# A change to a kernel

A Trainium2 kernel in raw Bass. Each change is traced through the code before it is run; then its result is given, and at the end why.

## The inputs

From the reference program:

~~~python
kernel_name = 'mk_decoder_postln_d1_seqx_r8_9449c5'
~~~

The reference program's inputs, by name, type and shape:

~~~text
x: float32 [32, 64, 128]
ctx_1024: float32 [32, 64, 128]
mask_BxS2_bf1: bool [32, 64]
L0_attn_beta: float32 [16]
L0_attn_Wq: float32 [128, 128]
L0_attn_bq: float32 [128]
L0_attn_Wk: float32 [128, 128]
L0_attn_bk: float32 [128]
L0_attn_Wv: float32 [128, 128]
L0_attn_bv: float32 [128]
L0_attn_Wo: float32 [128, 128]
L0_attn_bo: float32 [128]
L0_xattn_W_q: float32 [128, 128]
L0_xattn_W_kv: float32 [128, 256]
L0_xattn_W_c: float32 [128, 128]
L0_ffn_w_gate: float32 [128, 8]
L0_ffn_c_fc: float32 [8, 128, 384]
L0_ffn_c_proj: float32 [8, 192, 128]
~~~

## The kernel

This version passes the check below. Parts that the changes do not touch are left out, as marked.

~~~python
from contextlib import ExitStack
import numpy as np
import concourse.bass as bass
from concourse import mybir
ALU = mybir.AluOpType
ACT = mybir.ActivationFunctionType
AX = mybir.AxisListType
F32 = mybir.dt.float32
BF16 = mybir.dt.bfloat16
U32 = mybir.dt.uint32
U8 = mybir.dt.uint8
S, B, C = 32, 64, 128
N = S * B
H, D = 16, 8
T = 128
NT = N // T
CT = 4
CH = CT * T
NC = N // CH
# ... lines 20 to 27 left out
UW = UT * T
E, K2, CAP = 8, 2, 512
F = 192
FR = F - 128
ROW = C + 2
EPS = 1e-5
# ... lines 34 to 42 stand in the diff
HEAD_MAJOR = (8 * (P_ // 64) + P_ % 8) * D + (P_ % 64) // 8
def constants():
    k = np.zeros((128, K_COLS), np.float32)
    k[:, K_ID:K_ID + 128] = np.eye(128)
    k[:, K_TRI:K_TRI + 128] = np.triu(np.ones((128, 128)), 1)
    s = np.arange(S)
    k[:, K_CAUSAL:K_CAUSAL + S] = (s[None, :] >= (np.arange(128) % S)[:, None])
    w = (1.0 / np.float32(10000.0) ** (np.arange(1, D + 1, 2, dtype=np.float32) / np.float32(D))).astype(np.float32)
    d = HEAD_MAJOR % D
    angle = np.arange(1, B + 1, dtype=np.float32)[None, :] * w[d // 2][:, None]
    sign = np.where(d % 2 == 0, -1.0, 1.0)[:, None]
    scale = 1.0 / np.sqrt(np.float64(D))
    k[:, K_COSQ:K_COSQ + B] = np.cos(angle) * scale
    k[:, K_SINQ:K_SINQ + B] = np.sin(angle) * sign * scale
# ... lines 57 to 63 stand in the diff
        part = bits.view(np.float32)[0]
        for p in (r, 64 + r):
            k[p, K_COEF:K_COEF + 3] = (1.0, part, -part)
        rest -= np.float64(part)
    assert rest == 0
    k[:, K_COEF + 3] = EPS
    k[:, K_SLOT:K_SLOT + J] = (P_[:, None] % 8 == np.arange(J)[None, :])
    k[:, K_NEG:K_NEG + H] = -1.0 * (P_[:, None] % H == np.arange(H)[None, :])
    dest = (np.arange(NT)[None, :, None] * T + np.arange(T)[:, None, None] + N * np.arange(K2)[None, None, :])
    blank = np.zeros((128, ROW), np.float32)
    blank.view(np.uint32)[:, C] = int(UNUSED)
    return k, dest.astype(np.uint32).reshape(128, NT * K2), blank
def decoder_layer(nc, xT_d, ctxT_d, mask_d, maskT_d, cols_d, w1_d, w2_d, wg_d, fc_d, proj_d, const_d, dest_d, blank_d, out):
    with ExitStack() as ctx:
        def sb(name, shape, dt=F32):
            return ctx.enter_context(nc.sbuf_tensor(name, shape, dt))
        def sem(name):
            return ctx.enter_context(nc.semaphore(name))
        slots_d = nc.dram_tensor("slots_d", (E * CAP, ROW), F32, kind="Internal").ap()
        picks_d = nc.dram_tensor("picks_d", (K2 * N, C), F32, kind="Internal").ap()
# ... lines 84 to 88 left out
        wg = sb("wg", [128, E])
        fc = sb("fc", [128, E, 2 * F])
        pj0 = sb("pj0", [128, E, C])
        pj1 = sb("pj1", [128, E, C])
        cst = sb("cst", [128, K_COLS])
# ... lines 94 to 96 left out
        dest = sb("dest", [128, NT, K2], U32)
        blank = sb("blank", [128, ROW])
        tri = sb("tri", [128, 128], BF16)
        ones = sb("ones", [128, 128], BF16)
# ... lines 101 to 113 left out
        x2T = sb("x2T", [128, CH])
# ... lines 115 to 117 left out
        stats = sb("stats", [128, 3 * NT, 6])
        mv = sb("mv", [128, 3 * NT, 2])
# ... lines 120 to 140 left out
        xrow = early[:, 0:NT * K2 * ROW].rearrange("p (t k n) -> p t k n", t=NT, k=K2)
# ... lines 142 to 148 left out
        ys = [wflat[:, YB + e * CT * C:YB + (e + 1) * CT * C].rearrange("p (j n) -> p j n", j=CT) for e in range(YS)]
        xeT = [ra[:, 0, :], ra[:, 1, :]]
        sil = [soft[:, 2 * i:2 * i + 2, :] for i in range(2)]
        hid = [work[:, 2 * i:2 * i + 2, :] for i in range(2)]
        vflat = VB[:, :, :, :, :].rearrange("p a x g v -> p (a x g v)")
        Y = [vflat[:, k * NT * C:(k + 1) * NT * C].rearrange("p (t c) -> p t c", c=C) for k in range(2)]
        Z = vflat[:, 2 * NT * C:3 * NT * C].rearrange("p (t c) -> p t c", c=C)
        R = vflat[:, 3 * NT * C:4 * NT * C].rearrange("p (t c) -> p t c", c=C)
        gl = sb("gl", [128, CT, E])
# ... lines 158 to 171 stand in the diff
        PB = ctx.enter_context(nc.psum_tensor("PB", [128, 2, 512], F32))
        P4, P5, P6, P7 = (ctx.enter_context(nc.psum_tensor(f"P{i}", [128, 512], F32))[:, :] for i in (4, 5, 6, 7))
        PS2 = [PA, PB]
        ld_x = [sem(f"ld_x{c}") for c in range(NC)]
        ld_wqk, ld_wvo, ld_cst, ld_cols = sem("ld_wqk"), sem("ld_wvo"), sem("ld_cst"), sem("ld_cols")
        ld_ctx, ld_w2, ld_mask, ld_mcol, ld_dest, ld_blank = (
            sem(n) for n in ("ld_ctx", "ld_w2", "ld_mask", "ld_mcol", "ld_dest", "ld_blank"))
        ld_wg, ld_fc, ld_pj, init_d = sem("ld_wg"), sem("ld_fc"), sem("ld_pj"), sem("init_d")
        z_wide = [sem(f"z_wide{i}") for i in range(2)]
        z_vb = [sem(f"z_vb{i}") for i in range(2)]
        z_pj, vn_ones, ones_ready = sem("z_pj"), sem("vn_ones"), sem("ones_ready")
        pe_bias, bias_ready, sc_ready, xb_ready = sem("pe_bias"), sem("bias_ready"), sem("sc_ready"), sem("xb_ready")
        rows_ready, mcol_ready = sem("rows_ready"), sem("mcol_ready")
        act_chain, dve_chain, pool_chain = sem("act_chain"), sem("dve_chain"), sem("pool_chain")
        widened_pool = sem("widened_pool")
        widened = [sem(f"widened{i}") for i in range(2)]
        pe_qk, pe_v, pe_s1, pe_pv1, pe_out1, pe_t1 = (sem(n) for n in ("pe_qk", "pe_v", "pe_s1", "pe_pv1", "pe_out1", "pe_t1"))
        sp_abs, sp_lin, sp_exp, sp_ln, sp_w, sp_done = (sem(n) for n in ("sp_abs", "sp_lin", "sp_exp", "sp_ln", "sp_w", "sp_done"))
        v_copied = sem("v_copied")
        vb1_in = [sem(f"vb1_in{i}") for i in range(2)]
        vb2_in = [sem(f"vb2_in{i}") for i in range(2)]
        p1_ready, rden1, o_norm1, o_ready1 = sem("p1_ready"), sem("rden1"), sem("o_norm1"), sem("o_ready1")
        mv1, r01, shift1, norm1, x1T_ready = sem("mv1"), sem("r01"), sem("shift1"), sem("norm1"), sem("x1T_ready")
        pe_k, k_evac, k_done, pe_q, q_evac, q_done, pe_q0, q0_mul, q0_done = (
            sem(n) for n in ("pe_k", "k_evac", "k_done", "pe_q", "q_evac", "q_done", "pe_q0", "q0_mul", "q0_done"))
        pe_s2, max_ready, pe_sub, exp_done, pt_ready, pe_pv2 = (
# ... lines 198 to 205 stand in the diff
            sem(n) for n in ("pe_te", "xeT_ready", "pe_h", "sil_ready", "hid_ready", "pe_y", "ys_ready"))
        picked = [sem(f"picked{e}") for e in range(E)]
        y_in = [sem(f"y_in{c}") for c in range(NC)]
        mv3, r03, shift3, norm3, last_half = sem("mv3"), sem("r03"), sem("shift3"), sem("norm3"), sem("last_half")
        y_sum, stored = sem("y_sum"), sem("stored")
        def col(a, b=None):
            return cst[:, a:(a + 1 if b is None else b)]
        ident = cst[:, K_ID:K_ID + 128]
# ... lines 214 to 223 stand in the diff
        def table(key_col):
            return cst[:, None, key_col:key_col + B].to_broadcast([128, CH // B, B])
        def by_s(ap):
# ... lines 227 to 238 stand in the diff
                                            bounds_check=E * CAP - 1, oob_is_err=False).then_inc(scattered, 16)
        def expert_psum(e):
            if e % 2:
                return PB[:, 0, :], PB[:, 1, :], P5[:, :]
            return PA[:, 0, :], PA[:, 1, :], P6[:, :]
        block = ctx.enter_context(nc.Block())
        @block.sync
        def _(sp):
# ... lines 247 to 252 left out
            def widen(w):
# ... lines 254 to 260 left out
                elif w < NC + 2:
# ... lines 262 to 266 left out
            def place1(c):
                sp.wait_ge(v_copied, c + 1)
# ... lines 269 to 276 left out
            def place2(c):
                b = (c + 1) % 2
                sp.wait_ge(v_copied, NC + c + 1)
# ... lines 280 to 306 left out
            sp.wait_ge(scattered, 16 * NT * K2)
            for e in range(E):
                sp.dma_start(et[e][:, :, :], slots_d[e * CAP:(e + 1) * CAP, :].rearrange("(p j) n -> p j n", j=CT)).then_inc(et_in[e], 16)
            for e in range(E):
                sp.wait_ge(picked[e], 16 * CT)
            for c in range(NC):
                for k in range(K2):
                    sp.dma_start(Y[k][:, c * CT:(c + 1) * CT, :],
                                 picks_d[k * N + c * CH:k * N + (c + 1) * CH, :].rearrange("(t p) n -> p t n", p=T)).then_inc(y_in[c], 16)
# ... lines 316 to 325 left out
        def _(pool):
            chain = [0]
            def link(ins):
                chain[0] += 1
                ins.then_inc(pool_chain, 1)
                pool.wait_ge(pool_chain, chain[0])
            def softplus_rest(c, r):
# ... lines 333 to 336 left out
                pool.tensor_tensor(wbuf[n], ebuf[n], wbuf[n], ALU.add).then_inc(sp_w, 1)
            def rope_sum(s, cos, sin, dst):
                pool.tensor_tensor(by_s(ra[:, s, :]), by_s(ra[:, s, :]), table(cos), ALU.mult)
                link(pool.tensor_tensor(by_s(rb[:, s, :]), by_s(rb[:, s, :]), table(sin), ALU.mult))
                return pool.tensor_tensor(dst, ra[:, s, :], rb[:, s, :], ALU.add)
# ... lines 342 to 346 left out
            def rope_q(c):
                pool.wait_ge(q_evac, 2 * c)
# ... lines 349 to 363 left out
            pool.tensor_scalar(nrow[:, :], mask8, col(K_COEF + 2), col(K_COEF + 1), ALU.mult, ALU.add).then_inc(rows_ready, 1)
            pool.wait_ge(ld_mcol, 16)
            pool.tensor_scalar(mcol[:, :], mcol8[:, :], 1.0, 0.0, ALU.mult, ALU.add).then_inc(mcol_ready, 1)
            for c in range(NC):
                rope_k(c)
            rope_q(1)
            rope_q(2)
            for b in range(2):
# ... lines 372 to 379 stand in the diff
                    pool.indirect_dma_start(out=picks_d, out_offset=bass.IndirectOffsetOnAxis(ap=et[e][:, j, C:C + 1].bitcast(U32), axis=0),
                                            in_=ys[e % YS][:, j, :], in_offset=None,
                                            bounds_check=K2 * N - 1, oob_is_err=False).then_inc(picked[e], 16)
            for c in range(NC):
                pool.wait_ge(y_in[c], 32)
                pool.tensor_tensor(Z[:, c * CT:(c + 1) * CT, :], Y[0][:, c * CT:(c + 1) * CT, :], Y[1][:, c * CT:(c + 1) * CT, :], ALU.add).then_inc(y_sum, 1)
        @block.scalar
        def _(act):
            chain = [0]
            def link(ins):
                chain[0] += 1
                ins.then_inc(act_chain, 1)
                act.wait_ge(act_chain, chain[0])
            act.dma_start(cols[:, :], cols_d).then_inc(ld_cols, 16)
            act.dma_start(cst[:, :], const_d).then_inc(ld_cst, 16)
            act.preload_act_table_set("natural_log_exp_and_others")
            act.wait_ge(ld_cols, 16)
            link(act.activation(scol[:, 3:4], cols[:, 0:1], ACT.Exp, scale=-1.0))
            link(act.mul(scol[:, 0:1], scol[:, 3:4], float(D) ** -0.5))
# ... lines 399 to 401 left out
            def softplus(c, r):
# ... lines 403 to 407 left out
                act.activation(xlin[n], QK_BANK[n], ACT.Identity, scale=scol[:, 0:1], bias=scol[:, 1 + r:2 + r]).then_inc(sp_lin, 1)
                if n == 0:
                    act.wait_ge(pe_bias, 1)
                    act.activation(obias[:, :], PB[:, 1, 0:1], ACT.Identity, bias=cols[:, 3:4]).then_inc(bias_ready, 1)
                act.wait_ge(sp_abs, n + 1)
                act.activation(ebuf[n], ebuf[n], ACT.Exp, scale=-1.0).then_inc(sp_exp, 1)
                act.wait_ge(sp_exp, n + 1)
                act.activation(lbuf[n], ebuf[n], ACT.Ln, bias=1.0).then_inc(sp_ln, 1)
            def v_copy(n, bank):
# ... lines 417 to 423 left out
                act.copy(vn[:, n % 2, :, :, 0:D], bank[:, :].rearrange("p (i h d) -> p i h d", i=CT, h=H)).then_inc(v_copied, 1)
            def norm1_start(u):
# ... lines 426 to 429 left out
                act.activation(r0[:, a:b], lnv[:, a:b], ACT.Exp, scale=-0.5).then_inc(r01, 1)
# ... lines 431 to 439 left out
            def x1T_copy(u):
# ... lines 441 to 445 left out
                act.copy(dst, P6[:, 0:UW].rearrange("p (b s) -> p b s", s=S)).then_inc(x1T_ready, 1)
            def k_copy(c, half):
# ... lines 448 to 452 left out
                act.copy((ra, rb)[half][:, c % 2, :], (P6 if c == 0 else P7)[:, :]).then_inc(k_evac, 1)
            def q_copy(c, half):
# ... lines 455 to 459 left out
                act.copy((ra, rb)[half][:, (c + 1) % 2, :], P6[:, :]).then_inc(q_evac, 1)
# ... lines 461 to 464 left out
            act.dma_start(mask8, mask_d.to_broadcast([128, N])).then_inc(ld_mask, 16)
# ... lines 466 to 473 left out
            act.dma_start(dest[:, :, :], dest_d.rearrange("p (t k) -> p t k", k=K2)).then_inc(ld_dest, 16)
            for k in range(2, NU + 5):
# ... lines 476 to 496 left out
                if k == 5:
                    act.wait_ge(ld_blank, 16)
                    act.dma_start(slots_d.rearrange("(p j) n -> p j n", p=128),
                                  blank[:, None, :].to_broadcast([128, E * CAP // 128, ROW])).then_inc(init_d, 16)
                if k == 6:
                    act.dma_start(picks_d.rearrange("(p j) n -> p j n", p=128),
                                  blank[:, None, 0:C].to_broadcast([128, K2 * N // 128, C])).then_inc(init_d, 16)
            def exp2(t):
                act.wait_ge(pe_sub, t + 1)
                if t == 0:
                    act.wait_ge(mcol_ready, 1)
                if t >= 2:
# ... lines 509 to 536 stand in the diff
                for c in due(k, 1):
                    if c + 1 < NC:
                        q_copy(c + 1, 1)
                for c in due(k, 3):
                    if c < 2:
# ... lines 542 to 553 stand in the diff
                    act.dma_start(wg[:, :], wg_d).then_inc(ld_wg, 16)
                if k == 8:
                    for b in range(2):
                        act.wait_ge(widened[b], widened_count(NC + b))
                    act.dma_start(pj1[64:128, :, :], proj_d[:, 128:F, :].rearrange("e p n -> p e n")).then_inc(ld_pj, 16)
# ... lines 559 to 562 left out
            def xeT_copy(e):
# ... lines 564 to 566 left out
                act.copy(xeT[e % 2], P4[:, :]).then_inc(xeT_ready, 1)
# ... lines 568 to 574 left out
            def weigh(e):
# ... lines 576 to 578 left out
                for j in range(CT):
                    act.activation(ys[e % YS][:, j, :], P7[:, j * C:(j + 1) * C], ACT.Copy,
                                   scale=et[e][:, j, C + 1:C + 2]).then_inc(ys_ready, 1)
# ... lines 582 to 591 left out
            for c in range(NC + 1):
                if c < NC:
# ... lines 594 to 596 left out
                    act.activation(r0[:, a:b], lnv[:, a:b], ACT.Exp, scale=-0.5).then_inc(r03, 1)
# ... lines 598 to 603 left out
        def _(pe):
            def project_qk(n):
# ... lines 606 to 611 left out
                if n == 7:
                    pe.wait_ge(v_copied, 2)
# ... lines 614 to 684 left out
            def project_k(c, half):
# ... lines 686 to 689 left out
                elif c == 1 and half == 0:
                    pe.wait_ge(v_copied, NC)
                else:
                    pe.wait_ge(k_evac, 2 * c + half)
                pe.matmul((P6 if c == 0 else P7)[:, :], w2[:, 2 + half, :], ctxT[:, c * CH:(c + 1) * CH], start=True, stop=True).then_inc(pe_k, 1)
# ... lines 695 to 702 left out
            pe.wait_ge(v_copied, 1)
            project_v(1, P7)
            project_qk(6)
            for k in range(NU + 4):
# ... lines 707 to 722 left out
                if k == 4:
                    pe.wait_ge(v_copied, 3)
# ... lines 725 to 730 left out
                if k == NU + 1:
                    pe.wait_ge(v_copied, NC + 1)
# ... lines 733 to 735 left out
            def project_q0(hf):
# ... lines 737 to 739 left out
                else:
                    pe.wait_ge(v_copied, NC + 2)
                for half in range(2):
                    bank = ((P4, P5), (P6, P7))[hf][half]
                    pe.matmul(bank[:, 0:CH // 2], w2[:, half, :], x1T[:, hf * CH // 2:(hf + 1) * CH // 2],
                              start=True, stop=True).then_inc(pe_q0, 1)
            def project_q(c, half):
                if half:
                    pe.wait_ge(q_evac, 2 * c - 1)
                elif c == 1:
                    pe.wait_ge(q0_done, 2)
# ... lines 751 to 775 stand in the diff
                if t >= 2:
                    pe.wait_ge(exp_done, t - 1)
                for r in range(R2):
                    for q in range(2):
                        a = t * T + q * B
                        pe.matmul(PS2[t % 2][64 * q:64 * q + 64, r, :], ones[64 * r:64 * r + 64, 0:64],
                                  nrow[64 * r:64 * r + 64, None, a:a + B].to_broadcast([64, J, B]), start=True, stop=False)
                if t in (0, 2):
                    pe.wait_ge(q0_done, 1 + t // 2)
                elif i == 0:
# ... lines 786 to 788 left out
                for r in range(R2):
                    for q in range(2):
                        a = i * T + q * B
# ... lines 792 to 795 left out
            def subtract(t):
                pe.wait_ge(max_ready, t + 1)
                for r in range(R2):
                    for a in range(G):
                        ps = slice(32 * a, 32 * a + 32)
                        ins = pe.matmul(PS2[t % 2][ps, r, :], mT[ps, t % 2, :],
                                        negE[ps, r * J:(r + 1) * J, None].to_broadcast([32, J, B]), start=False, stop=True,
                                        skip_group_check=True)
                ins.then_inc(pe_sub, 1)
            def values2(t):
# ... lines 806 to 811 left out
                else:
                    pe.wait_ge(q0_done, 2)
                for i in range(I):
                    for k in range(2):
                        for g in range(G):
                            h = I * g + i
# ... lines 818 to 857 stand in the diff
            project_q0(1)
            for k in range(NT + 8):
                if k < NT:
                    scores2(k)
# ... lines 862 to 877 stand in the diff
                    if c + 1 < NC:
                        project_q(c + 1, 1)
                for c in due(k, 2):
                    if c < 2:
                        pe.wait_ge(q_evac, 2 * (c + 1))
                        project_v(NC + 2 + c, P6)
            def turn_rows(e):
# ... lines 885 to 887 left out
                for j in range(CT):
                    ins = pe.transpose(P4[:, j * T:(j + 1) * T], et[e][:, j, 0:C], ident)
# ... lines 890 to 902 left out
            def expert_out(e):
# ... lines 904 to 908 left out
                for j in range(CT):
                    o = P7[:, j * C:(j + 1) * C]
                    pe.matmul(o, hid[e % 2][:, 0, j * T:(j + 1) * T], pj0[:, e, :], start=True, stop=False)
                    ins = pe.matmul(o, hid[e % 2][:, 1, j * T:(j + 1) * T], pj1[:, e, :], start=False, stop=True)
# ... lines 913 to 923 left out
        def _(dve):
            chain = [0]
            def link(ins):
                chain[0] += 1
                ins.then_inc(dve_chain, 1)
                dve.wait_ge(dve_chain, chain[0])
# ... lines 930 to 932 left out
            def softplus(c, r):
# ... lines 934 to 948 left out
                dve.tensor_tensor((qs, ks)[r][c % 2], xlin[n], wbuf[n], ALU.add).then_inc(sp_done, 1)
            def causal(u):
# ... lines 951 to 955 left out
                dve.tensor_tensor(P1[u % 2][:, :, :, :, :].rearrange("p r i j s -> p (r i j) s"),
                                  PA[:, :, :].rearrange("p r (a s) -> p (r a) s", s=S),
                                  cst[:, None, K_CAUSAL:K_CAUSAL + S].to_broadcast([128, R2 * UT * J, S]), ALU.mult).then_inc(p1_ready, 1)
            def tail1(u):
                pv = PB[:, u % 2, 0:UT * I * G * V9].rearrange("p (a g v) -> p a g v", g=G, v=V9)
                dve.wait_ge(pe_pv1, u + 1)
                dve.reciprocal(rden[:, u % 2, :, :], pv[:, :, :, D]).then_inc(rden1, 1)
# ... lines 963 to 971 left out
            def moments1(u):
# ... lines 973 to 976 left out
                for i in range(UT):
                    dve.bn_aggr(mv[:, UT * u + i, :], stats[:, UT * u + i, :]).then_inc(mv1, 1)
            def newton(a, b):
                link(dve.tensor_tensor(r1[:, a:b], r0[:, a:b], r0[:, a:b], ALU.mult))
                link(dve.scalar_tensor_tensor(r1[:, a:b], mv[:, a:b, 1], EPS, r1[:, a:b], ALU.add, ALU.mult))
                link(dve.tensor_scalar(r1[:, a:b], r1[:, a:b], -0.5, 1.5, ALU.mult, ALU.add))
                link(dve.tensor_tensor(rstd[:, a:b], r1[:, a:b], r0[:, a:b], ALU.mult))
                return dve.scalar_tensor_tensor(shift[:, a:b], mv[:, a:b, 0], -1.0, rstd[:, a:b], ALU.mult, ALU.mult)
            def newton1(u):
                dve.wait_ge(r01, u + 1)
                newton(UT * u, UT * (u + 1)).then_inc(shift1, 1)
            def residual1(c):
                dve.wait_ge(bias_ready, 1)
                dve.wait_ge(ld_x[c], 16)
                dve.tensor_scalar(xb[:, c * CH:(c + 1) * CH], xT[:, c * CH:(c + 1) * CH], obias[:, 0:1], None, ALU.add).then_inc(xb_ready, 1)
# ... lines 992 to 998 left out
            for k in range(NU + 3):
# ... lines 1000 to 1010 left out
                    softplus(3, 0)
                if k == 4:
                    softplus(3, 1)
                if 3 <= k <= NU + 2:
                    newton1(k - 3)
# ... lines 1016 to 1026 stand in the diff
            for hf in range(2):
                ba, bb = ((P4, P5), (P6, P7))[hf]
                w = CH // 2
                cos, sin = (cst[:, None, a:a + B].to_broadcast([128, w // B, B]) for a in (K_COSQ, K_SINQ))
                ta, tb = soft[:, 0, hf * w:(hf + 1) * w], soft[:, 1, hf * w:(hf + 1) * w]
                dve.wait_ge(pe_q0, 2 * hf + 1)
                dve.tensor_tensor(by_s(ta), by_s(ba[:, 0:w]), cos, ALU.mult).then_inc(q0_mul, 1)
                dve.wait_ge(pe_q0, 2 * hf + 2)
                dve.tensor_tensor(by_s(tb), by_s(bb[:, 0:w]), sin, ALU.mult).then_inc(q0_mul, 1)
                dve.wait_ge(q0_mul, 2 * hf + 2)
                dve.tensor_tensor(qT2[:, 0, hf * w:(hf + 1) * w], ta, tb, ALU.add).then_inc(q0_done, 1)
            dve.wait_ge(q0_done, 2)
            pv = pv2.rearrange("p (i g v) -> p i g v", i=I, g=G)
            def weight_sums(t):
                dve.wait_ge(pe_pv2, t + 1)
                dve.reciprocal(rden[:, t % 2, 0:I, :], pv[:, :, :, D]).then_inc(rden2, 1)
            def divide(t):
                dve.wait_ge(rden2, t + 1)
                dve.tensor_tensor(O[:, t % 2, 0, :, :, :].rearrange("p g i d -> p i g d"), pv[:, :, :, 0:D],
                                  rden[:, t % 2, 0:I, :, None].to_broadcast([128, I, G, D]), ALU.mult).then_inc(o_norm2, 1)
# ... lines 1047 to 1063 stand in the diff
                b = t % 2
                dve.wait_ge(pe_s2, t + 1)
                link(dve.tensor_reduce(mx2[:, b, :], scores_of(t), AX.X, ALU.max))
                link(dve.tensor_copy(mparts[:, b, 0:H], mx2[:, b, :]))
                link(dve.tensor_tensor(mparts[:, b, H:2 * H], mx2[:, b, :], mparts[:, b, 0:H], ALU.subtract))
                if t >= 2:
                    dve.wait_ge(pe_sub, t - 1)
                dve.transpose(mT[:, b, :], mparts[:, b, :]).then_inc(max_ready, 1)
            def turn_probs(t):
                dve.wait_ge(exp_done, t + 1)
# ... lines 1074 to 1114 stand in the diff
                if 1 <= k <= NT:
                    turn_probs(k - 1)
                if 2 <= k <= NT + 1:
# ... lines 1118 to 1134 stand in the diff
            for e in range(E):
                pa, pg, pm = expert_psum(e)
                dve.wait_ge(sil_ready, e + 1)
                if e >= 2:
                    dve.wait_ge(pe_y, e - 1)
                dve.tensor_tensor(hid[e % 2][:, 0, :], sil[e % 2][:, 0, :], pg, ALU.mult)
                dve.tensor_tensor(hid[e % 2][64:128, 1, :], sil[e % 2][64:128, 1, :], pm[64:128, :], ALU.mult).then_inc(hid_ready, 1)
            for c in range(NC + 1):
                if c < NC:
                    dve.wait_ge(y_sum, c + 1)
                    a, b = c * CT, (c + 1) * CT
                    link(dve.tensor_tensor(Z[:, a:b, :], Z[:, a:b, :], xrow[:, a:b, 0, 0:C], ALU.add))
                    for t in range(a, b):
                        ins = dve.bn_stats(stats[:, 2 * NT + t, :], Z[:, t, :])
                    link(ins)
                    for t in range(a, b):
                        dve.bn_aggr(mv[:, 2 * NT + t, :], stats[:, 2 * NT + t, :]).then_inc(mv3, 1)
                if c:
                    dve.wait_ge(r03, c)
                    newton(2 * NT + (c - 1) * CT, 2 * NT + c * CT).then_inc(shift3, 1)
            dve.wait_ge(shift3, NC)
            for t in range(NT - CT // 2, NT):
                dve.tensor_scalar(R[:, t, :], Z[:, t, :], mv[:, 2 * NT + t, 0:1], rstd[:, 2 * NT + t:2 * NT + t + 1],
                                  ALU.subtract, ALU.mult).then_inc(last_half, 1)
def _lay_out(i):
    f = lambda n: np.asarray(i[n])
    p, swap = HEAD_MAJOR, HEAD_MAJOR ^ 1
    wq, wkv = f("L0_xattn_W_q"), f("L0_xattn_W_kv")
    wk, wv = wkv[:, :C], wkv[:, C:]
    fc = f("L0_ffn_c_fc")
    fc = np.concatenate([fc[:, :, 0:128], fc[:, :, F:F + 128], fc[:, :, 128:F], fc[:, :, F + 128:]], axis=2)
    k, dest, blank = constants()
    mask = np.ascontiguousarray(f("mask_BxS2_bf1")).view(np.uint8).reshape(N)
# ... lines 1168 to 1194 left out
~~~

## The check

Each version is built for the chip and then run in the instruction-level simulator with its race detector on. The run must end, and the outputs must be finite and agree with the reference within bounds. A version can fail by a data race, a semaphore race, a deadlock, NaN or inf, wrong values, a read of memory that it has not written, or a refusal by the build. The simulator fills memory that was never written with NaN and refuses most reads of bytes that still belong to an earlier tile.

## Change 1, to the kernel above

~~~diff
--- before.py
+++ after.py
@@ -34,9 +34,11 @@
 SP_SLOTS, POOL_SLOTS = range(0, 4), range(4, J)
 YS = 6
 UNUSED = 1e6
+GROUPS = [(0, 4), (4, 4), (8, 4), (12, 2), (14, 2)]
+NG = len(GROUPS)
 K_ID, K_TRI, K_CAUSAL = 0, 128, 256
 K_COSQ, K_SINQ, K_COSK, K_SINK = 288, 352, 416, 480
-K_RANK, K_BASE, K_COEF, K_SLOT = 544, 552, 560, 564
+K_RANK, K_BASE, K_LIM, K_COEF, K_SLOT = 544, 552, 560, 568, 572
 K_NEG = K_SLOT + J
 K_COLS = K_NEG + H
 P_ = np.arange(C)
@@ -57,7 +59,8 @@
     k[:, K_COSK:K_COSK + B] = np.cos(angle)
     k[:, K_SINK:K_SINK + B] = np.sin(angle) * sign
     k[:, K_RANK:K_RANK + E] = E - np.arange(E)
-    k[:, K_BASE:K_BASE + E] = CAP * np.arange(E)
+    k[0, K_BASE:K_BASE + E] = CAP * np.arange(E)
+    k[:, K_LIM:K_LIM + E] = CAP * (np.arange(E) + 1)
     rest = np.float64(-1e9)
     for r in range(3):
         bits = np.array([rest], np.float32).view(np.uint32) & np.uint32(0xFFFF0000)
@@ -158,14 +161,14 @@
         ge = sb("ge", [128, CT, E])
         gs = sb("gs", [128, CT, E])
         g1 = sb("g1", [128, CT])
-        gm = sb("gm", [128, K2, CT])
+        gm = sb("gm", [128, CT])
         gt = sb("gt", [128, CT, E])
         pick = sb("pick", [128, K2, CT, E])
-        mem = sb("mem", [128, CT + 1, E], BF16)
-        carry = [sb(f"carry{i}", [128, E]) for i in range(2)]
+        mem = sb("mem", [128, CT, E], BF16)
+        taken = sb("taken", [128, NG, E], BF16)
+        base = sb("base", [128, E], BF16)
         pos = sb("pos", [128, CT, E])
         pp = sb("pp", [128, K2, CT, E])
-        psel = sb("psel", [128, K2, CT])
         over = sb("over", [128, CT, E])
         slot = sb("slot", [128, NT, K2], U32)
         PA = ctx.enter_context(nc.psum_tensor("PA", [128, 2, 512], F32))
@@ -198,8 +201,8 @@
             sem(n) for n in ("pe_s2", "max_ready", "pe_sub", "exp_done", "pt_ready", "pe_pv2"))
         rden2, o_norm2, o_ready2, pe_out2, mv2, r02, shift2, norm2 = (
             sem(n) for n in ("rden2", "o_norm2", "o_ready2", "pe_out2", "mv2", "r02", "shift2", "norm2"))
-        pe_t2, x2T_ready, pe_gate, gate_sub, gate_exp, mem_ready, pe_cum, slot_ready = (
-            sem(n) for n in ("pe_t2", "x2T_ready", "pe_gate", "gate_sub", "gate_exp", "mem_ready", "pe_cum", "slot_ready"))
+        pe_t2, x2T_ready, pe_gate, gate_sub, gate_exp, mem_ready, taken_ready, pe_cum, slot_ready = (
+            sem(n) for n in ("pe_t2", "x2T_ready", "pe_gate", "gate_sub", "gate_exp", "mem_ready", "taken_ready", "pe_cum", "slot_ready"))
         scattered = sem("scattered")
         et_in = [sem(f"et_in{e}") for e in range(E)]
         pe_te, xeT_ready, pe_h, sil_ready, hid_ready, pe_y, ys_ready = (
@@ -214,10 +217,15 @@
         QK_BANK = [P4, P5, P6, PB[:, 0, :], P4, P5, P6, P7]
         def out1(u):
             return (P4, P5)[u % 2]
-        def out2(i):
-            return P4[:, i * T:(i + 1) * T]
-        gate_psum = P5[:, (CT + 1) * E:(2 * CT + 1) * E]
-        cum_psum = P5[:, 0:(CT + 1) * E]
+        def bank2(m):
+            return P6 if m == NG - 2 else P4
+        def gate_psum(m):
+            n = GROUPS[m][1]
+            return (P6 if m == NG - 1 else P5)[:, CT * E:(CT + n) * E].rearrange("p (t e) -> p t e", e=E)
+        def cum_psum(m):
+            return P5[:, 0:GROUPS[m][1] * E].rearrange("p (t e) -> p t e", e=E)
+        def behind(k, off):
+            return [m for m, (t0, n) in enumerate(GROUPS) if k == t0 + n - 1 + off]
         pv2 = P7[:, 0:I * G * V9]
         def due(k, off):
             return [(k - off) // CT] if k >= off and (k - off) % CT == 0 and (k - off) // CT < NC else []
@@ -227,12 +235,13 @@
             return ap.rearrange("p (s b) -> p s b", b=B)
         def widened_count(w):
             return 16 * (J * (w // 2 + 1) - (len(POOL_SLOTS) if w % 2 == 0 else 0))
-        def scatter(pool, c):
-            if c == 0:
+        def scatter(pool, m):
+            t0, n = GROUPS[m]
+            if m == 0:
                 pool.wait_ge(init_d, 32)
-            pool.wait_ge(slot_ready, c + 1)
-            pool.wait_ge(norm2, CT * (c + 1))
-            for t in range(c * CT, (c + 1) * CT):
+            pool.wait_ge(slot_ready, m + 1)
+            pool.wait_ge(norm2, t0 + n)
+            for t in range(t0, t0 + n):
                 for k in range(K2):
                     pool.indirect_dma_start(out=slots_d, out_offset=bass.IndirectOffsetOnAxis(ap=slot[:, t, k:k + 1], axis=0),
                                             in_=xrow[:, t, k, :], in_offset=None,
@@ -372,8 +381,8 @@
                 pool.wait_ge(widened[b], widened_count(NC + b))
             pool.memset(pj1[0:64, :, :], 0.0).then_inc(z_pj, 1)
             rope_q(3)
-            for c in range(NC):
-                scatter(pool, c)
+            for m in range(NG):
+                scatter(pool, m)
             for e in range(E):
                 for j in range(CT):
                     pool.wait_ge(ys_ready, CT * e + j + 1)
@@ -509,28 +518,32 @@
                     act.wait_ge(pt_ready, t - 1)
                 act.activation(SC[t % 2][:, :, :], PS2[t % 2][:, :, :].rearrange("p a (h b) -> p (a h) b", b=B), ACT.Exp,
                                scale=mcol[:, t:t + 1]).then_inc(exp_done, 1)
-            def norm2_start(c):
-                a, b = NT + c * CT, NT + (c + 1) * CT
-                act.wait_ge(mv2, CT * (c + 1))
+            def norm2_start(m):
+                t0, n = GROUPS[m]
+                a, b = NT + t0, NT + t0 + n
+                act.wait_ge(mv2, t0 + n)
                 link(act.activation(lnv[:, a:b], mv[:, a:b, 1], ACT.Ln, bias=col(K_COEF + 3)))
                 act.activation(r0[:, a:b], lnv[:, a:b], ACT.Exp, scale=-0.5).then_inc(r02, 1)
-            def apply2(c):
-                act.wait_ge(shift2, c + 1)
-                for i in range(CT):
-                    t = NT + c * CT + i
-                    act.activation(xrow[:, c * CT + i, :, 0:C], out2(i)[:, None, :].to_broadcast([128, K2, C]), ACT.Identity,
+            def apply2(m):
+                t0, n = GROUPS[m]
+                act.wait_ge(shift2, m + 1)
+                for i in range(n):
+                    t = NT + t0 + i
+                    act.activation(xrow[:, t0 + i, :, 0:C], bank2(m)[:, None, i * T:(i + 1) * T].to_broadcast([128, K2, C]), ACT.Identity,
                                    scale=rstd[:, t:t + 1], bias=shift[:, t:t + 1]).then_inc(norm2, 1)
-            def x2T_copy(c):
-                act.wait_ge(pe_t2, c + 1)
-                if c:
-                    act.wait_ge(pe_gate, c)
-                act.copy(x2T[:, :], P4[:, :]).then_inc(x2T_ready, 1)
-            def gate_exp_step(c):
-                act.wait_ge(gate_sub, c + 1)
-                act.activation(ge[:, :, :], gl[:, :, :], ACT.Exp).then_inc(gate_exp, 1)
-            for k in range(NT + 7):
-                for c in due(k, 7):
-                    norm2_start(c)
+            def x2T_copy(m):
+                n = GROUPS[m][1]
+                act.wait_ge(pe_t2, m + 1)
+                if m:
+                    act.wait_ge(pe_gate, m)
+                act.copy(x2T[:, 0:n * T], bank2(m)[:, 0:n * T]).then_inc(x2T_ready, 1)
+            def gate_exp_step(m):
+                n = GROUPS[m][1]
+                act.wait_ge(gate_sub, m + 1)
+                act.activation(ge[:, 0:n, :], gl[:, 0:n, :], ACT.Exp).then_inc(gate_exp, 1)
+            for k in range(NT + 6):
+                for m in behind(k, 4):
+                    norm2_start(m)
                 for c in due(k, 0):
                     if c + 1 < NC:
                         q_copy(c + 1, 0)
@@ -542,12 +555,12 @@
                         v_copy(NC + 2 + c, P6)
                 if k < NT:
                     exp2(k)
-                for c in due(k, 7):
-                    apply2(c)
-                for c in due(k, 8):
-                    x2T_copy(c)
-                for c in due(k, 9):
-                    gate_exp_step(c)
+                for m in behind(k, 4):
+                    apply2(m)
+                for m in behind(k, 5):
+                    x2T_copy(m)
+                for m in behind(k, 6):
+                    gate_exp_step(m)
                 if k == 1:
                     act.wait_ge(sp_done, 2 * NC)
                     act.dma_start(fc[:, :, :], fc_d.rearrange("p (e f) -> p e f", e=E)).then_inc(ld_fc, 16)
@@ -751,25 +764,12 @@
                 else:
                     pe.wait_ge(v_copied, NC + c + 1)
                 pe.matmul(P6[:, :], w2[:, half, :], x1T[:, c * CH:(c + 1) * CH], start=True, stop=True).then_inc(pe_q, 1)
-            issued = {"out": 0, "turn": 0, "gate": 0, "count": 0}
-            def bank4_free():
-                pe.wait_ge(q0_done, 1)
-                if issued["out"]:
-                    pe.wait_ge(norm2, CT * issued["out"])
-                if issued["turn"]:
-                    pe.wait_ge(x2T_ready, issued["turn"])
-            def bank5_free():
-                pe.wait_ge(q0_done, 1)
-                if issued["gate"]:
-                    pe.wait_ge(gate_sub, issued["gate"])
-                if issued["count"]:
-                    pe.wait_ge(slot_ready, issued["count"])
             def scores2(t):
                 c, i = divmod(t, CT)
                 b = c % 2
                 if t == 0:
                     pe.wait_ge(rows_ready, 1)
-                    pe.wait_ge(ones_ready, 3)
+                    pe.wait_ge(ones_ready, 4)
                     pe.wait_ge(p1_ready, NU)
                 if t == 1:
                     pe.wait_ge(o_norm1, NU)
@@ -818,40 +818,56 @@
                             ins = pe.matmul(pv2[32 * g:32 * g + 32, i * G * V9:(i + 1) * G * V9], PT[t % 2][:, h, k, :],
                                             VB[:, b, 2 * i2 + k, :, h * V9:(h + 1) * V9], start=(k == 0), stop=(k == 1))
                 ins.then_inc(pe_pv2, 1)
-            def project_out2(c):
-                pe.wait_ge(o_ready2, CT * (c + 1))
-                bank4_free()
-                issued["out"] += 1
-                for t in range(c * CT, (c + 1) * CT):
-                    o = out2(t % CT)
+            def project_out2(m):
+                t0, n = GROUPS[m]
+                pe.wait_ge(o_ready2, t0 + n)
+                if m == 0:
+                    pe.wait_ge(q0_done, 1)
+                elif m == NG - 2:
+                    pe.wait_ge(q_evac, 2 * (NC - 1))
+                    pe.wait_ge(v_copied, 2 * NC)
+                elif m == NG - 1:
+                    pe.wait_ge(x2T_ready, NG - 2)
+                else:
+                    pe.wait_ge(x2T_ready, m)
+                for i in range(n):
+                    t = t0 + i
+                    o = bank2(m)[:, i * T:(i + 1) * T]
                     pe.matmul(o, OT[:, (t // 2) % 4, (t % 2) * T:(t % 2 + 1) * T], w2[:, 5, :], start=True, stop=False)
                     ins = pe.matmul(o, x1T[:, t * T:(t + 1) * T], ident, start=False, stop=True)
-                ins.then_inc(pe_out2, 1)
-            def turn2(c):
-                bank4_free()
-                issued["turn"] += 1
-                for i in range(CT):
-                    t = c * CT + i
-                    pe.wait_ge(norm2, t + 1)
-                    ins = pe.transpose(P4[:, i * T:(i + 1) * T], xrow[:, t, 0, 0:C], ident)
+                ins.then_inc(pe_out2, n)
+            def turn2(m):
+                t0, n = GROUPS[m]
+                pe.wait_ge(norm2, t0 + n)
+                for i in range(n):
+                    ins = pe.transpose(bank2(m)[:, i * T:(i + 1) * T], xrow[:, t0 + i, 0, 0:C], ident)
                 ins.then_inc(pe_t2, 1)
-            def gate(c):
-                if c == 0:
+            def gate(m):
+                if m == 0:
                     pe.wait_ge(ld_wg, 16)
-                bank5_free()
-                issued["gate"] += 1
-                pe.wait_ge(x2T_ready, c + 1)
-                for i in range(CT):
-                    ins = pe.matmul(gate_psum[:, i * E:(i + 1) * E], x2T[:, i * T:(i + 1) * T], wg[:, :], start=True, stop=True)
+                    pe.wait_ge(q0_done, 1)
+                elif m == NG - 1:
+                    pe.wait_ge(x2T_ready, NG - 1)
+                else:
+                    pe.wait_ge(slot_ready, m)
+                pe.wait_ge(x2T_ready, m + 1)
+                for i in range(GROUPS[m][1]):
+                    ins = pe.matmul(gate_psum(m)[:, i, :], x2T[:, i * T:(i + 1) * T], wg[:, :], start=True, stop=True)
                 ins.then_inc(pe_gate, 1)
-            def count(c):
-                pe.wait_ge(mem_ready, c + 1)
-                bank5_free()
-                issued["count"] += 1
-                pe.matmul(cum_psum, tri[:, :], mem[:, :, :].rearrange("p t e -> p (t e)"), start=True, stop=True)
-                for j in range(CT):
-                    m = CT - j
-                    ins = pe.matmul(cum_psum[:, (j + 1) * E:], ones[:, :], mem[:, j:j + 1, :].to_broadcast([128, m, E]),
+            def count(m):
+                n = GROUPS[m][1]
+                o = cum_psum(m)
+                pe.wait_ge(mem_ready, m + 1)
+                pe.wait_ge(gate_sub, min(m + 1, NG - 1))
+                if m:
+                    pe.wait_ge(taken_ready, m)
+                    pe.wait_ge(slot_ready, m)
+                pe.matmul(o, tri[:, :], mem[:, 0:n, :], start=True, stop=True)
+                pe.matmul(o, ones[:, :], base[:, None, :].to_broadcast([128, n, E]), start=False, stop=True, skip_group_check=True)
+                for q in range(m):
+                    pe.matmul(o, ones[:, :], taken[:, q:q + 1, :].to_broadcast([128, n, E]), start=False, stop=True, skip_group_check=True)
+                for j in range(n - 1):
+                    ins = pe.matmul(o[:, j + 1:n, :], ones[:, :], mem[:, j:j + 1, :].to_broadcast([128, n - 1 - j, E]),
                                     start=False, stop=True, skip_group_check=True)
                 ins.then_inc(pe_cum, 1)
             project_q0(0)
@@ -862,16 +878,16 @@
                 for c in due(k, 0):
                     if c + 1 < NC:
                         project_q(c + 1, 0)
-                for c in due(k, 6):
-                    project_out2(c)
+                for m in behind(k, 3):
+                    project_out2(m)
                 if 2 <= k <= NT + 1:
                     values2(k - 2)
-                for c in due(k, 8):
-                    turn2(c)
-                for c in due(k, 9):
-                    gate(c)
-                for c in due(k, 11):
-                    count(c)
+                for m in behind(k, 5):
+                    turn2(m)
+                for m in behind(k, 6):
+                    gate(m)
+                for m in behind(k, 8):
+                    count(m)
                 if k < NT:
                     subtract(k)
                 for c in due(k, 1):
@@ -1016,11 +1032,10 @@
                 if 2 <= k <= NU + 1:
                     moments1(k - 2)
                 if k == 5:
-                    dve.memset(carry[0][:, :], 0.0)
-                    dve.memset(mem[:, :, :], 0.0)
                     dve.memset(ones[:, :], 1.0).then_inc(ones_ready, 1)
                     dve.tensor_copy(tri[:, :], cst[:, K_TRI:K_TRI + 128]).then_inc(ones_ready, 1)
                     dve.tensor_copy(negE[:, :], cst[:, K_NEG:K_NEG + H]).then_inc(ones_ready, 1)
+                    dve.tensor_copy(base[:, :], cst[:, K_BASE:K_BASE + E]).then_inc(ones_ready, 1)
             dve.wait_ge(ld_dest, 16)
             dve.tensor_copy(xrow[:, :, :, C].bitcast(U32), dest[:, :, :])
             dve.wait_ge(rows_ready, 1)
@@ -1047,17 +1062,17 @@
             def turn_out(t):
                 dve.wait_ge(o_norm2, t + 1)
                 if t >= 2 * CT:
-                    dve.wait_ge(pe_out2, t // CT - 1)
+                    dve.wait_ge(pe_out2, t - 2 * CT + 1)
                 dve.transpose(OT[:, (t // 2) % 4, (t % 2) * T:(t % 2 + 1) * T],
                               O[:, t % 2, 0, :, :, :].rearrange("p g i d -> p (g i d)")).then_inc(o_ready2, 1)
-            def moments2(c):
-                dve.wait_ge(pe_out2, c + 1)
-                for i in range(CT):
-                    ins = dve.bn_stats(stats[:, NT + c * CT + i, :], out2(i))
+            def moments2(m):
+                t0, n = GROUPS[m]
+                dve.wait_ge(pe_out2, t0 + n)
+                for i in range(n):
+                    ins = dve.bn_stats(stats[:, NT + t0 + i, :], bank2(m)[:, i * T:(i + 1) * T])
                 link(ins)
-                for i in range(CT):
-                    t = NT + c * CT + i
-                    dve.bn_aggr(mv[:, t, :], stats[:, t, :]).then_inc(mv2, 1)
+                for i in range(n):
+                    dve.bn_aggr(mv[:, NT + t0 + i, :], stats[:, NT + t0 + i, :]).then_inc(mv2, 1)
             def scores_of(t):
                 return PS2[t % 2][:, :, :].rearrange("p a (h b) -> p (a h) b", b=B)
             def maxima(t):
@@ -1074,41 +1089,49 @@
                 if t >= 2:
                     dve.wait_ge(pe_pv2, t - 1)
                 dve.transpose(PT[t % 2][:, :, :, :].rearrange("p h k s -> p (h k s)"), SC[t % 2][:, :, :].rearrange("p h b -> p (h b)")).then_inc(pt_ready, 1)
-            def route_a(c):
-                dve.wait_ge(pe_gate, c + 1)
-                p = gate_psum.rearrange("p (t e) -> p t e", e=E)
-                link(dve.tensor_reduce(g1[:, :], p, AX.X, ALU.max))
-                dve.tensor_tensor(gl[:, :, :], p, g1[:, :, None].to_broadcast([128, CT, E]), ALU.subtract).then_inc(gate_sub, 1)
-            def route_b(c):
-                dve.wait_ge(gate_exp, c + 1)
-                link(dve.tensor_reduce(g1[:, :], ge[:, :, :], AX.X, ALU.add))
-                link(dve.reciprocal(g1[:, :], g1[:, :]))
-                link(dve.tensor_tensor(gs[:, :, :], ge[:, :, :], g1[:, :, None].to_broadcast([128, CT, E]), ALU.mult))
-                rank = cst[:, None, K_RANK:K_RANK + E].to_broadcast([128, CT, E])
-                for k in range(K2):
-                    link(dve.tensor_reduce(gm[:, k, :], gs[:, :, :], AX.X, ALU.max))
-                    link(dve.tensor_tensor(gt[:, :, :], gs[:, :, :], gm[:, k, :, None].to_broadcast([128, CT, E]), ALU.is_equal))
-                    link(dve.tensor_tensor(gt[:, :, :], gt[:, :, :], rank, ALU.mult))
-                    link(dve.tensor_reduce(g1[:, :], gt[:, :, :], AX.X, ALU.max))
-                    link(dve.tensor_tensor(pick[:, k, :, :], rank, g1[:, :, None].to_broadcast([128, CT, E]), ALU.is_equal))
-                    if k == 0:
-                        link(dve.scalar_tensor_tensor(gs[:, :, :], pick[:, 0, :, :], -2.0, gs[:, :, :], ALU.mult, ALU.add))
-                if c:
-                    dve.wait_ge(pe_cum, c)
-                dve.tensor_tensor(mem[:, 0:CT, :], pick[:, 0, :, :], pick[:, 1, :, :], ALU.add).then_inc(mem_ready, 1)
-                dve.tensor_copy(xrow[:, c * CT:(c + 1) * CT, :, C + 1].rearrange("p t k -> p k t"), gm[:, :, :])
-            def route_c(c):
-                dve.wait_ge(pe_cum, c + 1)
-                cum = cum_psum.rearrange("p (t e) -> p t e", e=E)
-                base = cst[:, None, K_BASE:K_BASE + E].to_broadcast([128, CT, E])
-                link(dve.tensor_tensor(pos[:, :, :], cum[:, 0:CT, :], carry[c % 2][:, None, :].to_broadcast([128, CT, E]), ALU.add))
-                link(dve.tensor_scalar(over[:, :, :], pos[:, :, :], float(CAP), UNUSED, ALU.is_ge, ALU.mult))
-                dve.tensor_tensor(carry[(c + 1) % 2][:, :], cum[:, CT, :], carry[c % 2][:, :], ALU.add)
-                link(dve.tensor_tensor(pos[:, :, :], pos[:, :, :], base, ALU.add))
-                link(dve.tensor_tensor(pos[:, :, :], pos[:, :, :], over[:, :, :], ALU.add))
-                link(dve.tensor_tensor(pp[:, :, :, :], pos[:, None, :, :].to_broadcast([128, K2, CT, E]), pick[:, :, :, :], ALU.mult))
-                link(dve.tensor_reduce(psel[:, :, :], pp[:, :, :, :], AX.X, ALU.add))
-                dve.tensor_copy(slot[:, c * CT:(c + 1) * CT, :].rearrange("p t k -> p k t"), psel[:, :, :]).then_inc(slot_ready, 1)
+            def over_e(ap, n):
+                return ap[:, 0:n, None].to_broadcast([128, n, E])
+            def const_e(a, n):
+                return cst[:, None, a:a + E].to_broadcast([128, n, E])
+            def route_a(m):
+                n = GROUPS[m][1]
+                p = gate_psum(m)
+                dve.wait_ge(pe_gate, m + 1)
+                link(dve.tensor_reduce(g1[:, 0:n], p, AX.X, ALU.max))
+                dve.tensor_tensor(gl[:, 0:n, :], p, over_e(g1, n), ALU.subtract).then_inc(gate_sub, 1)
+                dve.wait_ge(gate_sub, m + 1)
+                link(dve.scalar_tensor_tensor(gt[:, 0:n, :], gl[:, 0:n, :], 0.0, const_e(K_RANK, n), ALU.is_ge, ALU.mult))
+                link(dve.tensor_reduce(g1[:, 0:n], gt[:, 0:n, :], AX.X, ALU.max))
+                link(dve.tensor_tensor(pick[:, 0, 0:n, :], const_e(K_RANK, n), over_e(g1, n), ALU.is_equal))
+            def route_b(m):
+                t0, n = GROUPS[m]
+                dve.wait_ge(gate_exp, m + 1)
+                link(dve.scalar_tensor_tensor(gs[:, 0:n, :], pick[:, 0, 0:n, :], -2.0, ge[:, 0:n, :], ALU.mult, ALU.add))
+                link(dve.tensor_reduce(gm[:, 0:n], gs[:, 0:n, :], AX.X, ALU.max))
+                link(dve.tensor_tensor(gt[:, 0:n, :], gs[:, 0:n, :], over_e(gm, n), ALU.is_equal))
+                link(dve.tensor_tensor(gt[:, 0:n, :], gt[:, 0:n, :], const_e(K_RANK, n), ALU.mult))
+                link(dve.tensor_reduce(g1[:, 0:n], gt[:, 0:n, :], AX.X, ALU.max))
+                link(dve.tensor_tensor(pick[:, 1, 0:n, :], const_e(K_RANK, n), over_e(g1, n), ALU.is_equal))
+                if m:
+                    dve.wait_ge(pe_cum, m)
+                dve.tensor_tensor(mem[:, 0:n, :], pick[:, 0, 0:n, :], pick[:, 1, 0:n, :], ALU.add).then_inc(mem_ready, 1)
+                link(dve.tensor_reduce(g1[:, 0:n], ge[:, 0:n, :], AX.X, ALU.add))
+                w = xrow[:, t0:t0 + n, :, C + 1]
+                link(dve.reciprocal(w[:, :, 0], g1[:, 0:n]))
+                dve.tensor_tensor(w[:, :, 1], w[:, :, 0], gm[:, 0:n], ALU.mult)
+                if m < NG - 1:
+                    dve.wait_ge(mem_ready, m + 1)
+                    with nc.allow_low_precision("small whole numbers"):
+                        dve.tensor_reduce(taken[:, m, :], mem[:, 0:n, :].rearrange("p t e -> p e t"), AX.X, ALU.add).then_inc(taken_ready, 1)
+            def route_c(m):
+                t0, n = GROUPS[m]
+                cum = cum_psum(m)
+                dve.wait_ge(pe_cum, m + 1)
+                link(dve.tensor_tensor(over[:, 0:n, :], cum, const_e(K_LIM, n), ALU.is_ge))
+                link(dve.scalar_tensor_tensor(pos[:, 0:n, :], over[:, 0:n, :], UNUSED, cum, ALU.mult, ALU.add))
+                link(dve.tensor_tensor(pp[:, :, 0:n, :], pos[:, None, 0:n, :].to_broadcast([128, K2, n, E]), pick[:, :, 0:n, :], ALU.mult))
+                with nc.allow_low_precision("whole numbers, one of eight not zero"):
+                    dve.tensor_reduce(slot[:, t0:t0 + n, :].rearrange("p t k -> p k t"), pp[:, :, 0:n, :], AX.X, ALU.add).then_inc(slot_ready, 1)
             for k in range(NT + 8):
                 if k < NT:
                     maxima(k)
@@ -1118,17 +1141,17 @@
                     weight_sums(k - 2)
                     divide(k - 2)
                     turn_out(k - 2)
-                for c in due(k, 11):
-                    route_c(c)
-                for c in due(k, 7):
-                    dve.wait_ge(r02, c + 1)
-                    newton(NT + c * CT, NT + (c + 1) * CT).then_inc(shift2, 1)
-                for c in due(k, 9):
-                    route_a(c)
-                for c in due(k, 10):
-                    route_b(c)
-                for c in due(k, 6):
-                    moments2(c)
+                for m in behind(k, 3):
+                    moments2(m)
+                for m in behind(k, 4):
+                    dve.wait_ge(r02, m + 1)
+                    newton(NT + GROUPS[m][0], NT + sum(GROUPS[m])).then_inc(shift2, 1)
+                for m in behind(k, 8):
+                    route_c(m)
+                for m in behind(k, 6):
+                    route_a(m)
+                for m in behind(k, 7):
+                    route_b(m)
             dve.wait_ge(pe_pv2, NT)
             for i in range(2):
                 link(dve.memset(hid[i][0:64, 1, :], 0.0))
~~~

### Trace

1. Hunks in order.
   - GROUPS gives ends 3, 7, 11, 13, 15, NG = 5. K_LIM is added and the later constant columns move.
   - K_BASE is filled on row 0 only; K_LIM holds 512(e+1).
   - SBUF: gm shrinks, mem loses a row, taken and base (BF16) are new, carry and psel go.
   - Semaphore taken_ready is new.
   - bank2 (P6 for m = 3, else P4), gate_psum (P6 for m = 4, else P5) and cum_psum (P5) replace fixed views; behind(k, off) replaces due.
   - scatter, the Pool loop and the ACT helpers go by group; the ACT loop has 22 trips.
   - PE: the bank4_free/bank5_free helpers are removed, explicit waits stand in project_out2, gate and count; pe_out2 rises by n; ones_ready is awaited at 4.
   - DVE: init of base, turn_out's wait, moments2, route_a/b/c and the loop order.

2. Constants. `k[0, K_BASE:...] = CAP * np.arange(E)` leaves rows 1..127 zero, so ones.T @ base gives 512e on every row. The largest value, 3584 = 7·512, is exact in BF16. K_COEF moves from 560 to 568, past K_LIM's 560..567, and K_SLOT to 572; every user goes by name. No overlap.

3. ones_ready. DVE increments four times at k == 5 (ones, tri, negE, base) and scores2(0) waits for 4. The count agrees, and base is written from cst before any count.

4. Trips by hand, off + end.
   - project_out2 and moments2 (3): 6, 10, 14, 16, 18.
   - norm2_start, newton, apply2 (4): 7, 11, 15, 17, 19.
   - turn2, x2T_copy (5): 8, 12, 16, 18, 20.
   - gate, route_a, gate_exp (6): 9, 13, 17, 19, 21.
   - route_b (7): 10, 14, 18, 20, 22.
   - count, route_c (8): 11, 15, 19, 21, 23.
   
   PE and DVE run k = 0..23, ACT 0..21, so no trip is lost.

5. Does P4 get overwritten early? project_out2(1) waits x2T_ready ≥ 1, project_out2(2) ≥ 2, and project_out2(4) ≥ `NG - 2` = 3, that is x2T_copy(2), the last reader of P4 before m = 4. turn2 waits `norm2, t0 + n`, which covers apply2, and apply2 follows moments2 through mv2 and shift2. P4 is protected.

6. Does P6 get overwritten early? project_out2(3) at k = 16 waits q_evac ≥ 6 and v_copied ≥ 8, the last printed copies out of P6 (q_copy(3,1) at k = 9, v_copy(7) at k = 7). gate(4) writes P6 columns 32..47 after x2T_ready ≥ 4, so x2T_copy(3) has finished. No collision in P6.

7. turn_out. `pe_out2 >= t - 2*CT + 1` at t = 8 asks for 1, met by the 4 of group 0; at t = 12 it asks for 5, met by 8 after group 1; at t = 15 it asks for 8. Slot (t//2)%4 at t = 12 was last read for t = 4, in group 1. At t = 14 it asks for 7, met only by 8, project_out2(1) at PE k = 10. Earlier than the use at k = 16.

8. DVE arithmetic. route_a marks gl ≥ 0 times rank, giving the lowest index among maxima. route_b takes ge − 2·pick, whose maximum is the second exponential; weights are 1/sum and gm/sum, since ge is 1 at the maximum. route_c: over·1e6 + cum, times pick, summed into U32 under allow_low_precision; values are whole numbers. Each two-input instruction has one PSUM operand at most. Values hold.

9. pick between groups. route_c(2) and route_a(3) both fall at k = 19 on DVE, route_c first in the loop body, and its pp product is linked, so pick is read before it is replaced. The DVE order is therefore route_c(2), then route_a(3).

10. The same trip on PE. The loop body reads `for m in behind(k, 5): turn2(m)`, then `for m in behind(k, 6): gate(m)`, then `for m in behind(k, 8): count(m)`. At k = 19: behind(19, 6) is 13 + 6, so m = 3; behind(19, 8) is 11 + 8, so m = 2. PE therefore issues gate(3) before count(2). Does gate(3) need anything that count(2) produces?

11. gate(3): m is neither 0 nor NG − 1 = 4, so the branch is `pe.wait_ge(slot_ready, m)`, slot_ready ≥ 3. slot_ready rises by one at the end of each route_c: route_c(0) gives 1, route_c(1) gives 2, route_c(2) gives 3. The third is required.

12. route_c(2) starts with `dve.wait_ge(pe_cum, m + 1)`, pe_cum ≥ 3. pe_cum rises once per count: count(0) at k = 11, count(1) at k = 15, count(2) at k = 19. Before gate(3) only two counts have been issued, so pe_cum is 2. The third increment sits behind gate(3)'s wait on the same PE stream. A wait blocks the instructions that follow it in that engine's program; the Trainium skill's page on TensorE lets only LDWEIGHTS be pulled forward and keeps matmuls in program order, so count(2) cannot pass.

13. Is another source of slot_ready or pe_cum possible? The printed lines show one increment each, in route_c and count; the left-out line ranges belong to other helpers and show no hint of one. The removed bank5_free used `issued["count"]`, the number of counts already issued, so there the wait asked for at most what PE had itself issued; the fixed m does not.

14. Earlier trips for comparison. gate(1) at k = 13 asks slot_ready ≥ 1 after count(0) at 11; gate(2) at k = 17 asks ≥ 2 after count(1) at 15. Both are met. The groups of two, two trips apart, bring gate's off 6 level with count's off 8, and k = 19 is the first meeting. At k = 21 gate(4) takes the other branch, x2T_ready ≥ 4, and would be free of this.

15. What stops: PE stands at gate(3). DVE at k = 19 has done newton's part only if ACT supplies r02 (norm2_start(4) needs mv2 = 16, met by project_out2(4) at PE k = 18), then stands in route_c(2). Pool has scattered groups 0 and 1 and stands at slot_ready ≥ 3. ACT reaches gate_exp_step(3) and waits gate_sub ≥ 4. No engine outside the cycle supplies either count.

16. Remaining places, briefly. count(m) waits mem_ready, gate_sub ≥ min(m+1, 4), taken_ready ≥ m and slot_ready ≥ m, all earlier on DVE than route_c(m). The start=False matmuls follow the start=True tri over all n·E columns, with no PE write to P5 between them, so bits stay set. scatter waits norm2 ≥ t0 + n. No other fault appears.

17. Weighing. The build has nothing printed to object to, and the earlier groups run with ordered accesses. The cycle gate(3) → slot_ready 3 → route_c(2) → pe_cum 3 → count(2) → behind gate(3) does not depend on timing. The forecast is that the run stops with PE and DVE waiting on each other at trip 19.

Verdict before the run: it deadlocks (chance of passing: 3 in 100).

### Result

The version deadlocked.

~~~text
DeadlockException: Deadlock detected!
simulate(): machine quiescent with 15 timeline(s) still parked — deadlock:
  Core 0: DVE waits for PE, PE waits for DVE.
  Core 0: DVE is stuck at I-3643 (TensorTensor, kernel.py:1130): pe_cum (Sem193) is 2 and must be >= 3. PE I-2634 (Matmult, kernel.py:870) would add 1, but comes 11 instructions after I-2621, where PE is stuck; 2 more instructions would add to it.
  Core 0: PE i
~~~

## Trying a fix

Steps 10 to 12 found this: DVE's stuck `pe_cum` wait, 2 against 3, is `route_c(2)`; PE I-2621 is `gate(3)` at trip 19, and I-2634 belongs to `count(2)`. The visible message is cut. The repair must issue `count` before `gate` within a trip.

~~~diff
--- before.py
+++ after.py
@@ -885,8 +885,8 @@
                 for m in behind(k, 5):
                     turn2(m)
+                for m in behind(k, 8):
+                    count(m)
                 for m in behind(k, 6):
                     gate(m)
-                for m in behind(k, 8):
-                    count(m)
                 if k < NT:
                     subtract(k)
~~~

`count(2)` needs only `mem_ready` 3, `gate_sub` 3, `taken_ready` 2 and `slot_ready` 2, all supplied by trip 18, so `route_c(2)` can release `gate(3)`. At trip 21 `count(3)` needs `gate_sub` 4, from `route_a(3)`, and precedes `gate(4)`, which writes P6. The slot wait still keeps `gate(3)` off live counts in P5. No count or space changes; the risk is a race or wrong value that the deadlock hid in the last two groups. Chance of passing: 86 in 100.

The patched version passed the check.

The run confirms that no deadlock remains and that the deadlock hid no race or wrong value that the check reports; the patched version was not run on a chip. The patch cures the fault: `gate(3)` keeps its wait, and `count(2)` no longer stands behind it. The try's "must" is too strong: the wait needs `count(2)` issued ahead of `gate(3)`, and another schedule of the trips could give that too. The patch gives up one freedom: at trip 21 `gate(4)`, which writes P6, now follows `count(3)` and its waits. The printed code shows no other place to mend.

## Why change 1 failed

The rule, from the code, is that a wait blocks everything behind it in its engine's program, so nothing that its release depends on, directly or through another engine, may stand behind it there. Before the change all groups had four tiles, and `due` with 9 for the gate and 11 for the count never put both in one trip. The Trainium skill's page on hangs names unsatisfiable semaphore waits as a cause, so a chip would hang too (not run).

The trace in hindsight. The forecast was right, and steps 10 to 12, which decided it, hold. Step 1 says that `behind` replaces `due`, but `due` stays in use for the q and v projections and their copies. Step 13 leaned in part on left-out lines when it said that no other source exists; the message, placing the next addition behind PE's stuck instruction, bears that out for `pe_cum`, while its printed part says nothing of `slot_ready`. The pass of the patched version also supports, for the simulator, what steps 5 to 9 and 16 concluded.

To carry over. When pieces of pipelined work are regrouped to unequal sizes, list for each trip which stages of which groups now meet, and check that on one engine no stage waits for a result that a stage issued after it, in the same trip or a later one, must first feed.
